# A change to a kernel

A Trainium2 kernel in raw Bass. Each change is traced through the code before it is run; then its result is given, and at the end why.

## The inputs

From the reference program:

~~~python
kernel_name = 'mk_decoder_postln_d2_seqx_r8_69ee01'
~~~

The reference program's inputs, by name, type and shape:

~~~text
x: float32 [32, 128, 128]
ctx_1024: float32 [32, 128, 128]
L0_attn_ln1_g: float32 [128]
L0_attn_ln1_b: float32 [128]
L0_attn_Wqkv: float32 [128, 384]
L0_attn_bqkv: float32 [384]
L0_attn_Wo: float32 [128, 128]
L0_attn_bo: float32 [128]
L0_attn_ln2_g: float32 [128]
L0_attn_ln2_b: float32 [128]
L0_attn_W1: float32 [128, 512]
L0_attn_b1: float32 [512]
L0_attn_W2: float32 [512, 128]
L0_attn_b2: float32 [128]
L0_xattn_W_Q: float32 [16, 128, 8]
L0_xattn_W_K: float32 [16, 128, 8]
L0_xattn_W_V: float32 [16, 128, 8]
L0_xattn_g_w: float32 [128, 128]
L0_xattn_g_b: float32 [128]
L0_xattn_out_w: float32 [128, 128]
L0_xattn_out_b: float32 [128]
L0_ffn_norm1_w: float32 [128]
L0_ffn_norm2_w: float32 [128]
L0_ffn_wq: float32 [128, 128]
L0_ffn_wk: float32 [128, 128]
L0_ffn_wv: float32 [128, 128]
L0_ffn_wo: float32 [128, 128]
L0_ffn_router_w: float32 [128, 8]
L0_ffn_sh_gate: float32 [128, 256]
L0_ffn_sh_up: float32 [128, 256]
L0_ffn_sh_down: float32 [256, 128]
L0_ffn_e_gate: float32 [8, 128, 256]
L0_ffn_e_up: float32 [8, 128, 256]
L0_ffn_e_down: float32 [8, 256, 128]
L1_attn_inW_f: float32 [512, 128]
L1_attn_convW_f: float32 [256, 1, 4]
L1_attn_convB_f: float32 [256]
L1_attn_xpW_f: float32 [40, 256]
L1_attn_dtW_f: float32 [256, 8]
L1_attn_dtB_f: float32 [256]
L1_attn_Alog_f: float32 [256, 16]
L1_attn_Dp_f: float32 [256]
L1_attn_outW_f: float32 [128, 256]
L1_attn_inW_b: float32 [512, 128]
L1_attn_convW_b: float32 [256, 1, 4]
L1_attn_convB_b: float32 [256]
L1_attn_xpW_b: float32 [40, 256]
L1_attn_dtW_b: float32 [256, 8]
L1_attn_dtB_b: float32 [256]
L1_attn_Alog_b: float32 [256, 16]
L1_attn_Dp_b: float32 [256]
L1_attn_outW_b: float32 [128, 256]
L1_xattn_W_Q: float32 [128, 128]
L1_xattn_W_K: float32 [128, 128]
L1_xattn_W_V: float32 [128, 128]
L1_xattn_W_O: float32 [128, 128]
L1_ffn_w_gate: float32 [384, 128]
L1_ffn_w_up: float32 [384, 128]
L1_ffn_w_down: float32 [128, 384]
~~~

## The kernel

This version passes the check below. Parts that the changes do not touch are left out, as marked.

~~~python
from contextlib import ExitStack
import numpy as np
import concourse.bass as bass
from concourse import mybir
ALU = mybir.AluOpType
ACT = mybir.ActivationFunctionType
F32 = mybir.dt.float32
BF16 = mybir.dt.bfloat16
U32 = mybir.dt.uint32
AX_X = mybir.AxisListType.X
B, T, D = 32, 128, 128
G = 4
NG = B // G
GT = G * T
BANK = 512
H, HD = 16, D // 16
QUAD = 32
NJ = T // QUAD
NK = H // NJ
# ... lines 20 to 30 left out
    def sb(self, name, shape, dt=F32):
        return self.stack.enter_context(self.nc.sbuf_tensor(f"{self.stage}_{name}", shape, dt))
    def ps(self, name, shape, dt=F32):
        return self.stack.enter_context(self.nc.psum_tensor(f"{self.stage}_{name}", shape, dt))
    def sem(self, name):
        semaphore = self.nc.alloc_semaphore(f"{self.stage}_{name}")
        COUNTED.append(semaphore)
        return semaphore
class Steps:
    def __init__(self, engine, sem, base=0, per_loop=0):
        self.engine, self.sem, self.base, self.n, self.per_loop = engine, sem, base, 0, per_loop
    def then(self, instruction):
        instruction.then_inc(self.sem, 1)
        self.n += 1
    def settle(self):
        self.engine.wait_ge(self.sem, self.base + self.n)
    def settle_apart(self, passed):
        self.settle()
        self.engine.sem_inc(passed, 1)
    def closed(self):
        assert self.n == self.per_loop, f"the loop's body has {self.n} steps"
# ... lines 52 to 54 left out
    steps.then(nc.vector.scalar_tensor_tensor(out=left, in0=out, scalar=-(q + 1.0), in1=largest, op0=ALU.mult, op1=ALU.add))
# ... lines 56 to 58 left out
    steps.then(nc.vector.scalar_tensor_tensor(out=out, in0=left, scalar=1.0 / q, in1=out, op0=ALU.mult, op1=ALU.add))
# ... lines 60 to 68 left out
def bn(ap, *dims):
    return bass.AP(ap.tensor, ap.offset, [ap.ap[0]] + [list(d) for d in dims])
def spread(ap, n):
    return bass.AP(ap.tensor, ap.offset, list(ap.ap) + [[0, n]])
def repeat(ap, n):
    return bass.AP(ap.tensor, ap.offset, [ap.ap[0], [0, n]] + list(ap.ap[1:]))
# ... lines 75 to 100 left out
    def root(self, nc, pool, c, n):
        pool.wait_ge(self.var_ready, n + 1)
        nc.gpsimd.tensor_tensor(self.rstd[:], self.var[:], c.minus_half[:], ALU.pow).then_inc(self.rstd_ready, 1)
    def apply(self, nc, dve, x, out, n, done):
        dve.wait_ge(self.rstd_ready, n + 1)
        for b in range(G):
            r = self.rstd[:, b:b + 1]
            if self.rms:
                nc.vector.tensor_scalar(out(b), x[:, b, :], r, None, ALU.mult).then_inc(done, 1)
            else:
                nc.vector.tensor_scalar(out(b), x[:, b, :], self.moments[:, b, 0:1], r, ALU.subtract, ALU.mult).then_inc(done, 1)
class Parts:
    SLOTS = 8
    ROWS = 7 * HD
    STEPS = 4
    HALF = 64
# ... lines 117 to 123 left out
        self.qT = m.sb("qT", [T, 2, H // 2, T], BF16)
        self.kT = m.sb("kT", [T, 2, H // 2, T], BF16)
# ... lines 126 to 162 left out
def all_steps(engine, before, step, after=2):
# ... lines 164 to 170 left out
def attention(nc, stage, x_all, y_all, c, p, rope):
    PAIRS, HALF, NS, SLOTS, RING = H // 2, 64, 3, 6, 3
    with ExitStack() as stack:
        m = Mem(nc, stack, stage)
        NP = 4 if rope else 2
        w_qk = m.sb("w_qk", [D, NP, D])
        w_v = m.sb("w_v", [D, D])
        w_o = m.sb("w_o", [D, D])
        gain = m.sb("gain", [D, 2])
        before = Norm(m, "before", rms=not rope)
# ... lines 181 to 187 left out
        v_wide = m.sb("v_wide", [T, 2, G, H, QUAD])
        top = m.sb("top", [T, 2, 2, PAIRS])
# ... lines 190 to 195 left out
        inv = m.sb("inv", [T, H])
        att = m.sb("att", [T, 2 * G, D])
        attT = m.sb("attT", [D, GT])
# ... lines 199 to 208 left out
        ps_s = m.ps("ps_s", [T, 2, NJ, T])
        ps_e = m.ps("ps_e", [T, 2, NJ, T])
        ps_o = m.ps("ps_o", [128, BANK])
        ps_u = m.ps("ps_u", [T, BANK])
        ps_r = m.ps("ps_r", [128, 2, BANK])
        loaded = m.sem("loaded")
# ... lines 215 to 217 left out
        filled = [m.sem(f"filled{bank}") for bank in range(2)]
        taken = [m.sem(f"taken{bank}") for bank in range(2)]
# ... lines 220 to 237 left out
        inv_ready = m.sem("inv_ready")
        att_ready = m.sem("att_ready")
        y_done = m.sem("y_done")
        dve_steps = m.sem("dve_steps")
        block = stack.enter_context(nc.Block())
        LAG_E, LAG_V, LAG_U, LAG_O, LEAD = 4, 5, 6, 2, 2
        FIRST, LAST = -LEAD * G, B + 2 * G
# ... lines 245 to 316 left out
        ALL_LOADED = 16 * p["n_loads"]
        @block.tensor
        def _(pe):
            def fill(key, emit):
                bank, n = AT[key]
                if n > 0:
                    pe.wait_ge(taken[bank], n)
                emit(ps_r[:, bank, :]).then_inc(filled[bank], 1)
            def turn_x(n):
                pe.wait_ge(xn_ready, (n + 1) * G)
                def emit(dst):
                    for b in range(G):
                        last = nc.tensor.transpose(dst[:, b * T:(b + 1) * T], xn[:, b, :], c.ident[:])
                    return last
                fill(("x", n), emit)
            def project(name, n, which):
                if which == 0:
                    bank, at = AT[("x", n)]
                    pe.wait_ge(taken[bank], at + 1)
                    if n == 0:
                        pe.wait_ge(loaded, ALL_LOADED)
                fill((name, n), lambda dst: nc.tensor.matmul(dst, w_qk[:, which, :], xnT[:, n % RING, :], start=True, stop=True))
            def values_in(n):
                def emit(dst):
                    for b in range(G):
                        last = nc.tensor.matmul(dst[:, b * D:(b + 1) * D], xnT[:, n % RING, b * T:(b + 1) * T], w_v[:], start=(b == 0), stop=(b == G - 1), skip_group_check=True)
                    return last
                fill(("v", n), emit)
# ... lines 345 to 382 left out
            def values(b):
# ... lines 384 to 409 left out
            def turn_att(n):
                pe.wait_ge(att_ready, (n + 1) * G)
                def emit(dst):
                    for b in range(G):
                        last = nc.tensor.transpose(dst[:, b * T:(b + 1) * T], att[:, n % 2 * G + b, :], c.ident[:])
                    return last
                fill(("a", n), emit)
            def output(n):
                bank, at = AT[("a", n)]
                pe.wait_ge(taken[bank], at + 1)
                def emit(dst):
                    for b in range(G):
                        last = nc.tensor.matmul(dst[:, b * D:(b + 1) * D], attT[:, b * T:(b + 1) * T], w_o[:], start=(b == 0), stop=(b == G - 1), skip_group_check=True)
                    return last
                fill(("o", n), emit)
# ... lines 425 to 590 left out
        def _(dve):
# ... lines 592 to 638 left out
            def add_x(n):
                bank, at = AT[("o", n)]
                dve.wait_ge(filled[bank], at + 1)
                rows = slice(n * G, (n + 1) * G)
                nc.vector.tensor_tensor(y_all[:, rows, :], ps_r[:, bank, :].rearrange("p (g d) -> p g d", g=G), x_all[:, rows, :], ALU.add).then_inc(taken[bank], 1)
# ... lines 644 to 674 left out
U = 2
def gelu_ffn(nc, stage, x_all, y_all, c, p):
    F = 4 * D
    KF = F // 128
    with ExitStack() as stack:
# ... lines 680 to 685 left out
        before = [Norm(m, f"before{u}") for u in range(U)]
        after = [Norm(m, f"after{u}") for u in range(U)]
# ... lines 688 to 691 left out
        total = m.sb("total", [T, U, G, D])
        ps_a = m.ps("ps_a", [D, U, GT])
        ps_h = m.ps("ps_h", [128, 4, GT])
        ps_y = m.ps("ps_y", [T, U, G, D])
        loaded = m.sem("loaded")
# ... lines 697 to 703 left out
        total_ready = m.sem("total_ready")
        x_ready = m.sem("x_ready")
        dve_steps = m.sem("dve_steps")
        pool_steps = m.sem("pool_steps")
        block = stack.enter_context(nc.Block())
        ALL_LOADED = 16 * 6
# ... lines 710 to 721 left out
        def _(pe):
            pe.wait_ge(loaded, ALL_LOADED)
            def turn(i):
                for u in range(U):
                    for b in range(G):
                        pe.wait_ge(yn_ready, (i * U + u) * G + b + 1)
                        last = nc.tensor.transpose(ps_a[:, u, b * T:(b + 1) * T], yn[:, u, b, :], c.ident[:])
                    last.then_inc(yn_turned, 1)
# ... lines 730 to 750 left out
        def _(act):
            act.wait_ge(loaded, ALL_LOADED)
            def copy_turned(i):
                for u in range(U):
                    act.wait_ge(yn_turned, i * U + u + 1)
                    nc.scalar.activation(ynT[:, u, :], ps_a[:, u, :], ACT.Identity, bias=gain[:, 1:2], scale=gain[:, 0:1]).then_inc(ynT_ready, 1)
# ... lines 757 to 785 left out
        def _(dve):
# ... lines 787 to 807 left out
            HALF = 2 * U * G
# ... lines 809 to 814 left out
def retention(nc, stage, x_all, ctx_dram, c, p):
    with ExitStack() as stack:
# ... lines 817 to 819 left out
        w_o = m.sb("w_o", [D, D])
# ... lines 821 to 825 left out
        xg = m.sb("xg", [T, G, D])
        ctx = m.sb("ctx", [T, G, D])
# ... lines 828 to 831 left out
        v_wide = m.sb("v_wide", [T, G, H, D])
# ... lines 833 to 843 left out
        after = Norm(m, "after")
        ps_s = m.ps("ps_s", [T, NJ, NK, T])
        ps_t = m.ps("ps_t", [T, 2, BANK])
        ps_a = m.ps("ps_a", [T, BANK])
        ps_o = m.ps("ps_o", [T, 3, D])
        loaded = m.sem("loaded")
        arrived = [m.sem(f"arrived{b}") for b in range(G)]
        padded = m.sem("padded")
# ... lines 852 to 860 left out
        scores_ready = m.sem("scores_ready")
# ... lines 862 to 871 left out
        x_ready = m.sem("x_ready")
        dve_steps = m.sem("dve_steps")
        pool_steps = m.sem("pool_steps")
        block = stack.enter_context(nc.Block())
        LOADS = ((w_qg[:, 0:D], p["w_q"]), (w_qg[:, D:2 * D], p["w_g"]), (w_kv[:, 0:D], p["w_k"]), (w_kv[:, D:2 * D], p["w_v"]),
                 (w_o[:], p["w_o"]), (b_g[:], all_rows(p["b_g"])), (b_o[:], all_rows(p["b_o"])),
                 (cos[:], p["cos"]), (sin[:], p["sin"]), (decay[:], p["decay"]))
        ALL_LOADED = 16 * len(LOADS)
# ... lines 880 to 899 left out
        def _(pe):
            pe.wait_ge(loaded, ALL_LOADED)
            def scores(i, b):
                pe.wait_ge(turn_taken, (i * G + b) * 2 + 2)
                if exists(i, b - 1):
                    pe.wait_ge(sim_ready, (i * G + b) * NJ)
                for two in range(NJ // 2):
                    for k in range(NK):
                        for j in (2 * two, 2 * two + 1):
                            r = slice(j % 2 * parts.HALF, j % 2 * parts.HALF + parts.ROWS)
                            pair = 2 * k + two
                            last = nc.tensor.matmul(ps_s[:, j, k, :], parts.kT[r, b % 2, pair, :], parts.qT[r, b % 2, pair, :],
                                                    start=(k == 0), stop=(k == NK - 1), skip_group_check=True)
                            if k == NK - 1:
                                last.then_inc(scores_ready, 1)
# ... lines 915 to 923 left out
            def values(i, b):
                for j in range(NJ):
                    pe.wait_ge(sim_ready, (i * G + b) * NJ + j + 1)
                    for k in range(NK):
                        h = head_at(j, k)
                        r = slice(k * QUAD, (k + 1) * QUAD)
                        last = nc.tensor.matmul(ps_o[r, 0, :], v_wide[:, b % G, h, r], sim[:, b % 2, j, k, :],
                                                start=(j == 0), stop=(j == NJ - 1), skip_group_check=True)
                last.then_inc(pv_ready, 1)
# ... lines 933 to 1018 left out
        def _(dve):
# ... lines 1020 to 1095 left out
            peeled, per_loop = steps.n, p["dve_steps"]
# ... lines 1097 to 1107 left out
def moe(nc, stage, x_all, y_all, c, p):
    E, F = 8, 256
    KF = F // 128
    ORDER = [E] + list(range(E))
    with ExitStack() as stack:
# ... lines 1113 to 1119 left out
        before = Norm(m, "before", rms=True)
        after = Norm(m, "after")
# ... lines 1122 to 1128 left out
        shifted = m.sb("shifted", [T, G, E])
# ... lines 1130 to 1134 left out
        at = m.sb("at", [T, G, 2])
# ... lines 1136 to 1149 left out
        loaded = m.sem("loaded")
# ... lines 1151 to 1165 left out
        exp_ready = m.sem("exp_ready")
# ... lines 1167 to 1169 left out
        x_ready = m.sem("x_ready")
        dve_steps = m.sem("dve_steps")
        passed = m.sem("passed")
        block = stack.enter_context(nc.Block())
        LOADS = ((w_gate[:, 0:E, :], p["e_gate"].rearrange("e d f -> d e f")), (w_gate[:, E, :], p["sh_gate"]),
# ... lines 1175 to 1178 left out
        ALL_LOADED = 16 * len(LOADS)
# ... lines 1180 to 1191 left out
        def _(pe):
            pe.wait_ge(loaded, ALL_LOADED)
            def turn(n):
                for b in range(G):
                    pe.wait_ge(yn_ready, n * G + b + 1)
                    last = nc.tensor.transpose(ps_a[:, b * T:(b + 1) * T], yn[:, b, :], c.ident[:])
                last.then_inc(yn_turned, 1)
# ... lines 1199 to 1238 left out
        def _(act):
            act.wait_ge(loaded, ALL_LOADED)
            def copy_turned(n, after_group):
                act.wait_ge(yn_turned, n + 1)
                if after_group is not None:
                    act.wait_ge(up_ready, (after_group + 1) * (NE * KF))
                nc.scalar.activation(ynT[:], ps_a[:], ACT.Copy, scale=gain[:, 0:1]).then_inc(ynT_ready, 1)
# ... lines 1246 to 1267 left out
            def group(i, more):
                at_i = bass.ds(i * G, G)
                nc.gpsimd.tensor_tensor(skip[:], x_all[:, at_i, :], y_all[:, at_i, :], ALU.add).then_inc(skip_ready, 1)
                if more:
                    before.root(nc, pool, c, i + 1)
                after.root(nc, pool, c, i)
# ... lines 1274 to 1278 left out
        def _(dve):
# ... lines 1280 to 1406 left out
            HEAD, per_loop = p["steps"]
# ... lines 1408 to 1419 left out
    def __init__(self, base, bank=0):
        self.base, self.bank, self.n = base, bank, 0
# ... lines 1422 to 1424 left out
def mamba(nc, stage, x_all, c, p):
    DT, N, R, W = 2, 16, D // 16, 4
    PAD = W - 1
    TP = T + PAD
    C2 = 2
    CH = N // C2
    S = CH * DT
    SLOTS = 4
# ... lines 1433 to 1436 left out
    with ExitStack() as stack:
# ... lines 1438 to 1448 left out
        xg = m.sb("xg", [T, G, D])
        xT = m.sb("xT", [D, 2, G, TP])
# ... lines 1451 to 1472 left out
        total = m.sb("total", [T, G, D])
        after = Norm(m, "after")
        ps_b = m.ps("ps_b", [128, 2, 2, C2, G // 2, T])
        ps_y = m.ps("ps_y", [128, 2, GT])
        ps_t = m.ps("ps_t", [128, 2, BANK])
        loaded = m.sem("loaded")
        prepared = m.sem("prepared")
        a_ready = m.sem("a_ready")
        group_in = m.sem("group_in")
        filled = m.sem("filled")
        taken = m.sem("taken")
# ... lines 1484 to 1500 left out
        total_ready = m.sem("total_ready")
        x_ready = m.sem("x_ready")
        dve_steps = m.sem("dve_steps")
        block = stack.enter_context(nc.Block())
        LOADS = []
# ... lines 1506 to 1519 left out
        ALL_LOADED = 16 * len(LOADS)
        PRO = 15
        PER = 2 * 10 + 2
        PREPARED = 5 + len(LOG1P_PAIRS) + 2 * DT
        ALL_TAKEN = 2
# ... lines 1525 to 1532 left out
        def fillings_before(d, s, more=True):
# ... lines 1534 to 1587 left out
        def _(pe):
            pe.wait_ge(loaded, ALL_LOADED)
            pe.wait_ge(prepared, PREPARED)
            def fill(f, emit):
                seq, bank = f.next()
                pe.wait_ge(taken, seq + 1)
                emit(ps_t[:, bank, :]).then_inc(filled, 1)
                return seq
            def turn_x(f, n):
                pe.wait_ge(group_in, n * 16 + 16)
                def emit(dst):
                    for b in range(G):
                        last = nc.tensor.transpose(dst[:, b * T:(b + 1) * T], xg[:, b, :], c.ident[:])
                    return last
# ... lines 1602 to 1614 left out
            def bc_dt(f, d):
                def emit(dst):
                    for t in range(DT):
                        last = nc.tensor.matmul(dst[0:R + 2 * N, :], w_bc[:, d, t, :], u[:, d, t, :], start=(t == 0), stop=(t == DT - 1))
                    return last
# ... lines 1620 to 1623 left out
            def b_columns(f, d):
                def emit(dst):
                    for at in range(G):
                        for t in range(DT):
                            for odd in range(2):
                                last = nc.tensor.matmul(dst[odd * HT:(odd + 1) * HT, at * N:(at + 1) * N], half_of(u, d, t, at, odd), w_bc[:, d, t, R:R + N],
                                                        start=(t == 0), stop=(t == DT - 1), skip_group_check=True)
                    return last
                fill(f, emit)
            def turn_du(f, d, t):
                def emit(dst):
                    for at in range(G):
                        for odd in range(2):
                            last = nc.tensor.matmul(dst[odd * HT:(odd + 1) * HT, at * 128:(at + 1) * 128], half_of(du, d, t, at, odd), c.ident[:],
                                                    start=True, stop=True, skip_group_check=True)
                    return last
# ... lines 1640 to 1670 left out
            def output(f, n, part):
# ... lines 1672 to 1767 left out
        def _(act):
# ... lines 1769 to 1773 left out
            def take(f, emit):
                seq, bank = f.next()
# ... lines 1776 to 1779 left out
            def copy_x(f):
                def emit(src):
                    src = src.rearrange("p (g t) -> p g t", g=G)
                    nc.scalar.copy(xT[:, 0, :, PAD:TP], src)
                    back = bn(src[:, 0, T - 1:T], (T, G), (-1, T))
                    return nc.scalar.copy(xT[:, 1, :, PAD:TP], back)
# ... lines 1786 to 1799 left out
            def softplus(f, steps, d, t, n):
# ... lines 1801 to 1803 left out
                if t == DT - 1:
                    act.wait_ge(taken, f.base + f.n + ALL_TAKEN)
# ... lines 1806 to 1866 left out
            steps = Steps(act, act_steps)
# ... lines 1868 to 1884 left out
        def _(pool):
            pool.memset(xT[:, :, :, 0:PAD], 0.0).then_inc(prepared, 1)
# ... lines 1887 to 1890 left out
            def spread_b(d, set_chunk):
                chunk = set_chunk % CH
                column = spread(b_col[:, d, :, chunk * C2:(chunk + 1) * C2], HT)
                one = bn(halves[:, 0:1], (0, G), (0, C2), (1, HT))
# ... lines 1895 to 1898 left out
            def group(i, more, first=False):
                for d in range(2):
                    head = d == 0 or more
                    for s in range(S):
# ... lines 1903 to 1905 left out
                        if s % DT == 0:
                            ahead = s // DT + DIAG_AHEAD
                            if ahead == CH and head:
                                pool.wait_ge(taken, taken_by(i, fillings_before(d, AT_BC + 1, more)))
# ... lines 1910 to 1916 left out
                        if s == AT_ROOT and d == 0 and not first:
                            after.root(nc, pool, c, i - 1)
            pool.wait_ge(prepared, PREPARED)
            pool.wait_ge(taken, 1 + 2 * DT + 2 + ALL_TAKEN)
# ... lines 1921 to 1927 left out
            after.root(nc, pool, c, NG - 1)
        @block.vector
        def _(dve):
            dve.wait_ge(loaded, ALL_LOADED)
            for d in range(2):
                nc.vector.tensor_tensor(w_tap[:, d, :, :], w_tap[:, d, :, :], repeat(w_in[:, d, 0:DT * 128], W), ALU.mult).then_inc(prepared, 1)
            nc.vector.tensor_tensor(halves[:], c.ident[:, 0:HT], c.ident[:, HT:T], ALU.add).then_inc(halves_made, 1)
# ... lines 1935 to 1952 left out
            def gating(d, n):
                dve.wait_ge(y_done, (n + 1) * CH)
                src = lambda t: t.rearrange("p r (g t) -> p (r g) t", g=G)
                dst = g[:, d, :, :, :].rearrange("p r g t -> p (r g) t") if d == 0 else bn(g[:, d, 0, 0, T - 1:T], (T, 2 * G), (-1, T))
                nc.vector.tensor_tensor(dst, src(ps_y[:]), src(sz[:, d, :, :]), ALU.mult).then_inc(g_ready, 1)
            def total_of(steps, n, copied):
                dve.wait_ge(taken, copied)
                nc.vector.tensor_tensor(total[:], half[:], x_all[:, bass.ds(n * G, G), :], ALU.add).then_inc(total_ready, 1)
                dve.wait_ge(total_ready, n + 1)
                after.take_moments(nc, steps, total[:])
            def finish(n):
                after.apply(nc, dve, total[:], lambda b: x_all[:, bass.ds(n * G + b, 1), :], n, x_ready)
                dve.wait_ge(x_ready, n * G + G)
            def group(i, more, steps, first=False):
                for d in range(2):
                    head = d == 0 or more
                    nd = 1 - d
                    for s in range(S):
# ... lines 1971 to 1979 left out
                        if head:
                            if s in AT_LOG:
                                log1p(steps, i * 2 + d + 1, s - AT_LOG[0])
                            if s == AT_LOG[-1]:
                                deltas(nd)
                        if d == 0 and not first:
                            if s == AT_TOTAL:
                                total_of(steps, i - 1, taken_by(i, fillings_before(0, AT_OUT + 1, more)))
                            if s == AT_FINISH:
                                finish(i - 1)
            HEAD = len(LOG1P_PAIRS)
            FIRST, per_loop = 2 * HEAD, 2 * HEAD + 2 * G
            steps = Steps(dve, dve_steps)
            for part in range(len(AT_LOG)):
                log1p(steps, 0, part)
            deltas(0)
            assert steps.n == HEAD
            steps = Steps(dve, dve_steps, HEAD)
            group(0, True, steps, first=True)
            assert steps.n == FIRST
            for i in range(1, NG - 1):
                steps = Steps(dve, dve_steps, i * per_loop + HEAD + FIRST - per_loop, per_loop)
                group(i, True, steps)
                steps.closed()
            steps = Steps(dve, dve_steps, (NG - 1) * per_loop + HEAD + FIRST - per_loop)
            group(NG - 1, False, steps)
            gating(1, NG * 2 - 1)
            total_of(steps, NG - 1, taken_by(NG - 1, fillings_before(1, S, False) + 1))
            finish(NG - 1)
def cross_attention(nc, stage, x_all, ctx_dram, c, p):
# ... lines 2010 to 2016 stand in the diff
        w_q = m.sb("w_q", [D, PADDED])
        w_k = m.sb("w_k", [D, PADDED])
        w_v = m.sb("w_v", [D, D])
        w_o = m.sb("w_o", [D, D])
        xg = m.sb("xg", [T, G, D])
        ctx = m.sb("ctx", [T, G, D])
        xT = m.sb("xT", [D, GT])
# ... lines 2024 to 2040 stand in the diff
        padded = m.sem("padded")
        filled = m.sem("filled")
        taken = m.sem("taken")
# ... lines 2044 to 2049 stand in the diff
        v_taken = m.sem("v_taken")
        values_ready = m.sem("values_ready")
        att_ready = m.sem("att_ready")
        out_ready = m.sem("out_ready")
        total_ready = m.sem("total_ready")
        x_ready = m.sem("x_ready")
        dve_steps = m.sem("dve_steps")
        block = stack.enter_context(nc.Block())
        LOADS = ((w_q[:, 0:D], p["w_q"]), (w_k[:, 0:D], p["w_k"]), (w_v[:], p["w_v"]), (w_o[:], p["w_o"]))
# ... lines 2059 to 2246 stand in the diff
    KF = F // 128
    PIECE = KF * GT
    RING = 4
    UP_EARLY = 5
    with ExitStack() as stack:
        m = Mem(nc, stack, stage)
        w_quant = m.sb("w_quant", [128, 3, F])
        w_T = m.sb("w_T", [128, 3, F])
        magic = m.sb("magic", [128, 2])
        amax_part = m.sb("amax_part", [128, 5])
        amax = m.sb("amax", [128, 5])
        scale = m.sb("scale", [128, 5])
        inv = m.sb("inv", [128, 5])
        inv_swish = m.sb("inv_swish", [128, 1])
        scale_both = m.sb("scale_both", [128, 1])
        amax_in = m.sb("amax_in", [128, 2, NG * KF])
        amax_left = m.sb("amax_left", [128, 2])
        amax_piece = m.sb("amax_piece", [128, 2, NG])
        xq = m.sb("xq", [T, 2, G, D])
        xqT = m.sb("xqT", [D, 2, GT])
        gate = m.sb("gate", [128, NG, KF, GT])
        up = m.sb("up", [128, NG, KF, GT])
        sig = m.sb("sig", [128, RING, PIECE])
        hidden = m.sb("hidden", [128, 2, KF, GT])
        total = m.sb("total", [T, 2, G, D])
        res = m.sb("res", [T, 2, G, D])
        after = [Norm(m, f"after{u}") for u in range(2)]
        ps_x = m.ps("ps_x", [128, 2, BANK])
        ps_f = m.ps("ps_f", [128, 2, KF, GT])
        loaded = m.sem("loaded")
# ... lines 2277 to 2300 left out
        total_ready = m.sem("total_ready")
        res_ready = m.sem("res_ready")
        stored = [m.sem(f"stored{u}") for u in range(2)]
        dve_steps = m.sem("dve_steps")
# ... lines 2305 to 2312 left out
        def _(sp):
            sp.dma_start(w_quant[:], c.w_rounded).then_inc(loaded, 16)
# ... lines 2315 to 2320 left out
        def _(pe):
            pe.wait_ge(loaded, 16)
            for n in range(3):
                for k in range(KF):
                    last = nc.tensor.transpose(ps_f[:, 0, n, k * 128:(k + 1) * 128], w_quant[:, n, k * 128:(k + 1) * 128], c.ident[:])
            last.then_inc(w_turned, 1)
            def turn_x(n):
                pe.wait_ge(xq_ready, n + 1)
                for b in range(G):
                    last = nc.tensor.transpose(ps_x[:, n % 2, b * T:(b + 1) * T], xq[:, n % 2, b, :], c.ident[:])
# ... lines 2331 to 2338 left out
            def project_down(n):
                pe.wait_ge(hidden_ready, n + 1)
                if n >= 2:
                    pe.wait_ge(total_ready, n - 1)
                for b in range(G):
                    for k in range(KF):
                        last = nc.tensor.matmul(ps_x[:, n % 2, b * D:(b + 1) * D], hidden[:, n % 2, k, b * T:(b + 1) * T], w_T[:, W_DOWN, k * 128:(k + 1) * 128],
                                                start=(b == 0 and k == 0), stop=(b == G - 1 and k == KF - 1), skip_group_check=True)
# ... lines 2347 to 2356 left out
        def _(act):
            act.wait_ge(w_turned, 1)
            nc.scalar.copy(w_T[:], ps_f[:, 0, :, 0:F]).then_inc(wT_ready, 1)
            def copy_x(n):
                act.wait_ge(xq_turned, n + 1)
                nc.scalar.copy(xqT[:, n % 2, :], ps_x[:, n % 2, :]).then_inc(xqT_ready, 1)
            def copy_ff(n):
                for w, dst in ((W_GATE, gate), (W_UP, up)):
                    for k in range(KF):
                        act.wait_ge(ff_ready, n * 2 * KF + w * KF + k + 1)
                        nc.scalar.copy(dst[:, n, k, :], ps_f[:, w, k, :]).then_inc(ff_taken, 1)
            def sigmoid(n):
# ... lines 2369 to 2374 left out
                nc.scalar.activation(s, s, ACT.Identity, bias=magic[:, 0:1], scale=65536.0).then_inc(sig_steps, 1)
                act.wait_ge(sig_steps, 2 * n + 2)
                nc.scalar.activation(s, s, ACT.Identity, bias=magic[:, 1:2]).then_inc(sig_ready, 1)
            def round_up(n):
                nc.scalar.activation(up_of(n), up_of(n), ACT.Identity, bias=magic[:, 0:1], scale=column_of(inv, A_UP)).then_inc(up_shifted, 1)
                act.wait_ge(up_shifted, n + 1)
                nc.scalar.activation(up_of(n), up_of(n), ACT.Identity, bias=magic[:, 1:2]).then_inc(up_ready, 1)
            def round_swish(n):
                nc.scalar.activation(gate_of(n), gate_of(n), ACT.Identity, bias=magic[:, 0:1], scale=inv_swish[:]).then_inc(swish_shifted, 1)
                act.wait_ge(swish_shifted, n + 1)
                nc.scalar.activation(gate_of(n), gate_of(n), ACT.Identity, bias=magic[:, 1:2]).then_inc(swish_rounded, 1)
            def round_hidden(n):
                if n >= 2:
                    act.wait_ge(down_ready, n - 1)
                nc.scalar.activation(hidden_of(n), gate_of(n), ACT.Identity, bias=magic[:, 0:1], scale=column_of(inv, A_OUT)).then_inc(hidden_shifted, 1)
# ... lines 2390 to 2411 left out
        def _(pool):
            for n, columns in enumerate((slice(A_X, A_X + 1), slice(A_UP, A_GATE + 1), slice(A_SWISH, A_SWISH + 1), slice(A_OUT, A_OUT + 1))):
                pool.wait_ge(part_ready, n + 1)
                nc.gpsimd.partition_all_reduce(amax[:, columns], amax_part[:, columns], 128, bass.bass_isa.ReduceOp.max).then_inc(amax_ready, 1)
            for n in range(NG):
                after[n % 2].root(nc, pool, c, n // 2)
        @block.vector
        def _(dve):
            steps = Steps(dve, dve_steps)
# ... lines 2421 to 2425 left out
            def round_x(n):
# ... lines 2427 to 2431 left out
                nc.vector.tensor_scalar(xq[:, n % 2, :, :], xq[:, n % 2, :, :], MAGIC, column_of(scale, A_X), ALU.subtract, ALU.mult).then_inc(xq_ready, 1)
            def measure(n):
                for w, src in ((W_GATE, gate), (W_UP, up)):
                    for k in range(KF):
                        dve.wait_ge(ff_taken, n * 2 * KF + w * KF + k + 1)
                        nc.vector.tensor_reduce(amax_in[:, 1 - w, n * KF + k:n * KF + k + 1], src[:, n, k, :], AX_X, ALU.max, apply_absolute_value=True).then_inc(ff_measured, 1)
            def round_gate(n):
                steps.then(nc.vector.tensor_scalar(gate_of(n), gate_of(n), column_of(inv, A_GATE), MAGIC, ALU.mult, ALU.add))
                steps.settle()
                nc.vector.tensor_scalar(gate_of(n), gate_of(n), MAGIC, column_of(scale, A_GATE), ALU.subtract, ALU.mult).then_inc(gate_ready, 1)
# ... lines 2442 to 2452 left out
            def add_x(n):
                u = n % 2
                dve.wait_ge(down_ready, n + 1)
                if n >= 2:
                    dve.wait_ge(res_ready, (n - 1) * G)
                nc.vector.scalar_tensor_tensor(out=total[:, u, :, :], in0=ps_x[:, u, :].rearrange("p (g d) -> p g d", g=G), scalar=column_of(scale, A_OUT),
                                               in1=x_all[:, n * G:(n + 1) * G, :], op0=ALU.mult, op1=ALU.add).then_inc(total_ready, 1)
                dve.wait_ge(total_ready, n + 1)
                after[u].take_moments(nc, steps, total[:, u, :, :])
# ... lines 2462 to 2506 left out
def build(nc, a, out):
    with ExitStack() as stack:
        m = Mem(nc, stack, "all")
        c = Consts()
        c.ident = m.sb("ident", [128, 128])
# ... lines 2512 to 2516 left out
        x_all = m.sb("x_all", [T, B, D])
        y_all = m.sb("y_all", [T, B, D])
        c.x_all, c.y_all = x_all, y_all
# ... lines 2520 to 2577 left out
def tables():
# ... lines 2579 to 2589 left out
    scale = (base[None, :] ** power).astype(f)
    ang = np.arange(T, dtype=f)[:, None] * (f(1.0) / f(10000.0) ** (np.arange(HD // 2, dtype=f) / f(HD // 2)))[None, :]
    both = []
# ... lines 2593 to 2615 left out
    orders = [n * D + order for n in range(2) for order in (straight, turned)]
# ... lines 2617 to 2639 left out
~~~

## The check

Each version is built for the chip and then run in the instruction-level simulator with its race detector on. The run must end, and the outputs must be finite and agree with the reference within bounds. A version can fail by a data race, a semaphore race, a deadlock, NaN or inf, wrong values, a read of memory that it has not written, or a refusal by the build. The simulator fills memory that was never written with NaN and refuses most reads of bytes that still belong to an earlier tile.

## Change 1, to the kernel above

~~~diff
--- before.py
+++ after.py
@@ -2010,7 +2010,9 @@
     XH, XD = 8, D // 8
     XK = XH // NJ
     PAIRS = G // 2
+    NP = NG * PAIRS
     N2 = 2 * T
+    E_SLOTS = 3
     with ExitStack() as stack:
         m = Mem(nc, stack, stage)
         PADDED = D + QUAD - XD
@@ -2024,17 +2026,17 @@
         ctxT = m.sb("ctxT", [D, GT])
         qT = m.sb("qT", [T, XK, GT])
         kT = m.sb("kT", [T, XK, GT])
-        v_wide = m.sb("v_wide", [T, G, XH, D])
-        e = m.sb("e", [T, PAIRS, XH, N2])
-        top = m.sb("top", [T, PAIRS, N2])
-        total_e = m.sb("total_e", [T, PAIRS, N2])
-        inv = m.sb("inv", [T, PAIRS, N2])
-        attT = m.sb("attT", [D, GT])
+        v_wide = m.sb("v_wide", [T, 2, G, XH, D])
+        e = m.sb("e", [T, E_SLOTS, XH, N2])
+        half_e = m.sb("half_e", [T, 2, XH // 2, N2])
+        top = m.sb("top", [T, 2, N2])
+        inv = m.sb("inv", [T, 2, N2])
+        attT = m.sb("attT", [D, PAIRS, N2])
         total = m.sb("total", [T, G, D])
         after = Norm(m, "after")
         ps_s = m.ps("ps_s", [T, NJ, XK, N2])
         ps_t = m.ps("ps_t", [T, 2, BANK])
-        ps_o = m.ps("ps_o", [T, BANK])
+        ps_o = m.ps("ps_o", [T, 2, N2])
         ps_y = m.ps("ps_y", [T, BANK])
         loaded = m.sem("loaded")
         group_in = m.sem("group_in")
@@ -2044,6 +2046,8 @@
         scores_ready = m.sem("scores_ready")
         shifted = m.sem("shifted")
         exp_ready = m.sem("exp_ready")
+        half_ready = m.sem("half_ready")
+        sum_ready = m.sem("sum_ready")
         inv_ready = m.sem("inv_ready")
         att_w_ready = m.sem("att_w_ready")
         v_filled = m.sem("v_filled")
@@ -2059,188 +2063,204 @@
         ALL_LOADED = 16 * len(LOADS)
         PER = 6
         ALL_TAKEN = 2
+        FIRST, LAST = -3, NP + 2 * PAIRS
+        pair_at = lambda n: 0 <= n < NP
+        group_at = lambda i: 0 <= i < NG
         @block.sync
         def _(sp):
+            for dst, src in ((xg, x_all), (ctx, ctx_dram)):
+                sp.dma_start(dst[:], src[:, 0:G, :]).then_inc(group_in, 16)
             for dst, src in LOADS:
                 sp.dma_start(dst, src).then_inc(loaded, 16)
-            for dst, src in ((xg, x_all), (ctx, ctx_dram)):
-                sp.dma_start(dst[:], src[:, 0:G, :]).then_inc(group_in, 16)
-            def next_group(i):
+            for i in range(1, NG):
+                sp.wait_ge(filled, (i - 1) * PER + 2)
                 for dst, src in ((xg, x_all), (ctx, ctx_dram)):
-                    sp.dma_start(dst[:], src[:, bass.ds(i * G, G), :]).then_inc(group_in, 16)
-            sp.wait_ge(filled, 2)
-            next_group(1)
-            for i in range(2, NG):
-                sp.wait_ge(filled, i * PER - PER + 2)
-                next_group(i)
+                    sp.dma_start(dst[:], src[:, i * G:(i + 1) * G, :]).then_inc(group_in, 16)
         @block.tensor
         def _(pe):
-            pe.wait_ge(loaded, ALL_LOADED)
-            pe.wait_ge(padded, 3)
-            def fill(seq, bank, emit):
+            def fill(seq, emit):
                 pe.wait_ge(taken, seq + 1)
-                emit(ps_t[:, bank, :]).then_inc(filled, 1)
+                emit(ps_t[:, seq % 2, :]).then_inc(filled, 1)
             def turn(src):
                 def emit(dst):
                     for b in range(G):
                         last = nc.tensor.transpose(dst[:, b * T:(b + 1) * T], src[:, b, :], c.ident[:])
                     return last
                 return emit
-            def turn_in(n, seq, bank):
-                pe.wait_ge(group_in, n * 32 + 32)
-                fill(seq, bank, turn(xg))
-                fill(seq + 1, 1 - bank, turn(ctx))
-            def project(seq, bank):
-                pe.wait_ge(taken, seq + 2 + ALL_TAKEN)
+            def turn_in(i):
+                pe.wait_ge(group_in, i * 32 + 32)
+                fill(i * PER, turn(xg))
+                fill(i * PER + 1, turn(ctx))
+            def project(i):
+                pe.wait_ge(taken, i * PER + 2 + ALL_TAKEN)
                 for o, (w, src) in enumerate(((w_q, xT), (w_q, xT), (w_k, ctxT), (w_k, ctxT))):
                     k = o % 2
-                    fill(seq + 2 + o, (bank + o) % 2, lambda dst: nc.tensor.matmul(dst, w[:, k * XD:k * XD + T], src[:], start=True, stop=True))
-            def values_in():
+                    fill(i * PER + 2 + o, lambda dst: nc.tensor.matmul(dst, w[:, k * XD:k * XD + T], src[:], start=True, stop=True))
+            def values_in(i):
+                if i >= 3:
+                    pe.wait_ge(total_ready, i - 2)
+                pe.wait_ge(taken, i * PER + 2 + ALL_TAKEN)
                 for b in range(G):
                     last = nc.tensor.matmul(ps_y[:, b * D:(b + 1) * D], ctxT[:, b * T:(b + 1) * T], w_v[:],
                                             start=(b == 0), stop=(b == G - 1), skip_group_check=True)
                 last.then_inc(v_filled, 1)
-            def scores(i, pair, first=False):
-                if not (first and pair == 0):
-                    pe.wait_ge(shifted, i * PAIRS + pair)
-                for n in range(2):
-                    t = slice((pair * 2 + n) * T, (pair * 2 + n + 1) * T)
+            def scores(n):
+                i, pair = n // PAIRS, n % PAIRS
+                if pair == 0:
+                    pe.wait_ge(taken, (i + 1) * PER + ALL_TAKEN)
+                if n > 0:
+                    pe.wait_ge(shifted, n)
+                for b in range(2):
+                    t = slice((pair * 2 + b) * T, (pair * 2 + b + 1) * T)
                     for k in range(XK):
                         for j in range(NJ):
                             r = slice(j * QUAD, j * QUAD + XD)
-                            last = nc.tensor.matmul(ps_s[:, j, k, n * T:(n + 1) * T], kT[r, k, t], qT[r, k, t],
-                                                    start=(n == 0 and k == 0), stop=(n == 1 and k == XK - 1), skip_group_check=True)
+                            last = nc.tensor.matmul(ps_s[:, j, k, b * T:(b + 1) * T], kT[r, k, t], qT[r, k, t],
+                                                    start=(b == 0 and k == 0), stop=(b == 1 and k == XK - 1), skip_group_check=True)
                 last.then_inc(scores_ready, 1)
-            def values(i, pair):
-                pe.wait_ge(att_w_ready, i * PAIRS + pair + 1)
-                for n in range(2):
-                    b = pair * 2 + n
+            def sum_heads(n):
+                pe.wait_ge(half_ready, n + 1)
+                if n > 0:
+                    pe.wait_ge(inv_ready, n)
+                if n >= 2:
+                    pe.wait_ge(att_ready, n - 1)
+                for j in range(XH // 2):
+                    last = nc.tensor.matmul(ps_o[:, 1, :], c.ident[:], half_e[:, n % 2, j, :], start=(j == 0), stop=(j == XH // 2 - 1), skip_group_check=True)
+                last.then_inc(sum_ready, 1)
+            def values(n):
+                i, pair = n // PAIRS, n % PAIRS
+                if pair == 0:
+                    pe.wait_ge(v_taken, i + 1)
+                pe.wait_ge(att_w_ready, n + 1)
+                if n > 0:
+                    pe.wait_ge(att_ready, n)
+                pe.wait_ge(inv_ready, min(n + 2, NP))
+                for b in range(2):
                     for at in range(XK):
                         for quad in range(NJ):
                             h = quad * XK + at
                             r = slice(quad * QUAD, (quad + 1) * QUAD)
-                            last = nc.tensor.matmul(ps_o[r, b * T:(b + 1) * T], v_wide[:, b, h, r], e[:, pair, h, n * T:(n + 1) * T],
-                                                    start=(b == 0 and at == 0), stop=(b == G - 1 and at == XK - 1), skip_group_check=True)
-                if pair == PAIRS - 1:
-                    last.then_inc(values_ready, 1)
+                            last = nc.tensor.matmul(ps_o[r, 0, b * T:(b + 1) * T], v_wide[:, i % 2, pair * 2 + b, h, r], e[:, n % E_SLOTS, h, b * T:(b + 1) * T],
+                                                    start=(b == 0 and at == 0), stop=(b == 1 and at == XK - 1), skip_group_check=True)
+                last.then_inc(values_ready, 1)
             def output(i):
-                pe.wait_ge(att_ready, i + 1)
+                pe.wait_ge(att_ready, (i + 1) * PAIRS)
+                pe.wait_ge(v_taken, min(i + 2, NG - 1) + 1)
+                if i > 0:
+                    pe.wait_ge(total_ready, i)
                 for b in range(G):
-                    last = nc.tensor.matmul(ps_y[:, b * D:(b + 1) * D], attT[:, b * T:(b + 1) * T], w_o[:],
+                    last = nc.tensor.matmul(ps_y[:, b * D:(b + 1) * D], attT[:, b // 2, b % 2 * T:(b % 2 + 1) * T], w_o[:],
                                             start=(b == 0), stop=(b == G - 1), skip_group_check=True)
                 last.then_inc(out_ready, 1)
-            def group(i, more, second=False):
-                first = isinstance(i, int) and i == 0
-                seq = i * PER + PER
-                pe.wait_ge(taken, seq + ALL_TAKEN)
-                scores(i, 0, first)
-                if not first:
-                    values(i - 1, 1)
-                if not first and not second:
-                    pe.wait_ge(total_ready, i - 1)
-                values_in()
-                if more:
-                    turn_in(i + 1, seq, 0)
-                pe.wait_ge(v_taken, i + 1)
-                if not first:
-                    output(i - 1)
-                scores(i, 1)
-                values(i, 0)
-                if more:
-                    project(seq, 0)
-            turn_in(0, 0, 0)
-            project(0, 0)
-            group(0, True)
-            group(1, True, second=True)
-            for i in range(2, NG - 1):
-                group(i, True)
-            group(NG - 1, False)
-            values(NG - 1, 1)
-            pe.wait_ge(total_ready, NG - 1)
-            output(NG - 1)
+            for n in range(FIRST, LAST + 1):
+                i, even = n // PAIRS, n % PAIRS == 0
+                if pair_at(n + 1):
+                    scores(n + 1)
+                if even and group_at(i - 2):
+                    output(i - 2)
+                if pair_at(n - 2):
+                    values(n - 2)
+                if even and group_at(i + 1):
+                    if i + 1 == 0:
+                        pe.wait_ge(loaded, ALL_LOADED)
+                        pe.wait_ge(padded, 4)
+                    project(i + 1)
+                if not even:
+                    if group_at(i + 1):
+                        values_in(i + 1)
+                    if group_at(i + 2):
+                        turn_in(i + 2)
+                if pair_at(n):
+                    sum_heads(n)
         @block.scalar
         def _(act):
             act.sem_inc(taken, ALL_TAKEN)
-            def copy_out(seq, bank, dst):
+            def copy_out(seq, dst):
                 act.wait_ge(filled, seq + 1)
-                nc.scalar.copy(dst, ps_t[:, bank, :]).then_inc(taken, 1)
-            def copy_turned(seq, bank):
-                copy_out(seq, bank, xT[:])
-                copy_out(seq + 1, 1 - bank, ctxT[:])
-            def copy_projected(seq, bank):
-                for o, dst in enumerate((qT[:, 0, :], qT[:, 1, :], kT[:, 0, :], kT[:, 1, :])):
-                    copy_out(seq + 2 + o, (bank + o) % 2, dst)
-            def exp(i, pair):
-                act.wait_ge(shifted, i * PAIRS + pair + 1)
-                nc.scalar.activation(e[:, pair, :, :], e[:, pair, :, :], ACT.Exp, scale=XD ** -0.5).then_inc(exp_ready, 1)
-            def copy_attention(i):
-                act.wait_ge(values_ready, i + 1)
-                nc.scalar.copy(attT[:], ps_o[:]).then_inc(att_ready, 1)
-            def group(i, more, first=False):
-                seq = i * PER + PER
-                exp(i, 0)
-                if not first:
-                    copy_attention(i - 1)
+                nc.scalar.copy(dst, ps_t[:, seq % 2, :]).then_inc(taken, 1)
+            def exp(n):
+                act.wait_ge(shifted, n + 1)
+                nc.scalar.activation(e[:, n % E_SLOTS, :, :], e[:, n % E_SLOTS, :, :], ACT.Exp, scale=XD ** -0.5).then_inc(exp_ready, 1)
+            def copy_attention(n):
+                act.wait_ge(values_ready, n + 1)
+                nc.scalar.copy(attT[:, n % PAIRS, :], ps_o[:, 0, :]).then_inc(att_ready, 1)
+            def copy_values(i):
                 act.wait_ge(v_filled, i + 1)
-                nc.scalar.copy(bn(v_wide[:, 0, 0, 0:1], (XH * D, G), (D + XD, XH), (1, XD)), ps_y[:].rearrange("p (g h d) -> p g h d", g=G, h=XH))\
+                nc.scalar.copy(bn(v_wide[:, i % 2, 0, 0, 0:1], (XH * D, G), (D + XD, XH), (1, XD)), ps_y[:].rearrange("p (g h d) -> p g h d", g=G, h=XH))\
                     .then_inc(v_taken, 1)
-                if more:
-                    copy_turned(seq, 0)
-                exp(i, 1)
-                if more:
-                    copy_projected(seq, 0)
-            act.wait_ge(padded, 3)
-            copy_turned(0, 0)
-            copy_projected(0, 0)
-            group(0, True, first=True)
-            for i in range(1, NG - 1):
-                group(i, True)
-            group(NG - 1, False)
-            copy_attention(NG - 1)
+            for n in range(FIRST, LAST + 1):
+                i, even = n // PAIRS, n % PAIRS == 0
+                if pair_at(n):
+                    exp(n)
+                if pair_at(n - 2):
+                    copy_attention(n - 2)
+                if even and group_at(i + 1):
+                    for o, dst in enumerate((qT[:, 0, :], qT[:, 1, :], kT[:, 0, :], kT[:, 1, :])):
+                        copy_out((i + 1) * PER + 2 + o, dst)
+                if not even:
+                    if group_at(i + 1):
+                        if i + 1 < 2:
+                            act.wait_ge(padded, 4)
+                        copy_values(i + 1)
+                    if group_at(i + 2):
+                        copy_out((i + 2) * PER, xT[:])
+                        copy_out((i + 2) * PER + 1, ctxT[:])
         @block.gpsimd
         def _(pool):
             pool.memset(w_q[:, D:PADDED], 0.0).then_inc(padded, 1)
             pool.memset(w_k[:, D:PADDED], 0.0).then_inc(padded, 1)
-            pool.memset(v_wide[:], 0.0).then_inc(padded, 1)
-            def group(i, first=False):
-                for pair in range(PAIRS):
-                    pool.wait_ge(inv_ready, i * PAIRS + pair + 1)
-                    nc.gpsimd.tensor_tensor(e[:, pair, :, :], e[:, pair, :, :], repeat(inv[:, pair, :], XH), ALU.mult).then_inc(att_w_ready, 1)
-                if not first:
-                    after.root(nc, pool, c, i - 1)
-            group(0, first=True)
-            for i in range(1, NG):
-                group(i)
-            after.root(nc, pool, c, NG - 1)
+            for slot in range(2):
+                pool.memset(v_wide[:, slot, :, :, :], 0.0).then_inc(padded, 1)
+            def add_half(n):
+                pool.wait_ge(exp_ready, n + 1)
+                if n >= 2:
+                    pool.wait_ge(sum_ready, n - 1)
+                nc.gpsimd.tensor_tensor(half_e[:, n % 2, :, :], e[:, n % E_SLOTS, 0:XH // 2, :], e[:, n % E_SLOTS, XH // 2:XH, :], ALU.add).then_inc(half_ready, 1)
+            def weigh(n):
+                pool.wait_ge(inv_ready, n + 1)
+                nc.gpsimd.tensor_tensor(e[:, n % E_SLOTS, :, :], e[:, n % E_SLOTS, :, :], repeat(inv[:, n % 2, :], XH), ALU.mult).then_inc(att_w_ready, 1)
+            for n in range(FIRST, LAST + 1):
+                i, even = n // PAIRS, n % PAIRS == 0
+                if pair_at(n):
+                    add_half(n)
+                if pair_at(n - 1):
+                    weigh(n - 1)
+                if not even and group_at(i - 2):
+                    after.root(nc, pool, c, i - 2)
         @block.vector
         def _(dve):
-            def pairs(steps, i):
-                for pair in range(PAIRS):
-                    dve.wait_ge(scores_ready, i * PAIRS + pair + 1)
-                    s = ps_s[:].rearrange("p j k n -> p (j k) n")
-                    steps.then(nc.vector.tensor_reduce(top[:, pair, :], s.rearrange("p h n -> p n h"), AX_X, ALU.max))
-                    steps.settle()
-                    nc.vector.tensor_tensor(e[:, pair, :, :], s, repeat(top[:, pair, :], XH), ALU.subtract).then_inc(shifted, 1)
-                    dve.wait_ge(exp_ready, i * PAIRS + pair + 1)
-                    steps.then(nc.vector.tensor_reduce(total_e[:, pair, :], e[:, pair, :, :].rearrange("p h n -> p n h"), AX_X, ALU.add))
-                    steps.settle()
-                    nc.vector.reciprocal(inv[:, pair, :], total_e[:, pair, :]).then_inc(inv_ready, 1)
-            def finish(steps, i):
+            steps = Steps(dve, dve_steps)
+            def shift(n):
+                dve.wait_ge(scores_ready, n + 1)
+                s = ps_s[:].rearrange("p j k n -> p (j k) n")
+                steps.then(nc.vector.tensor_reduce(top[:, n % 2, :], s.rearrange("p h n -> p n h"), AX_X, ALU.max))
+                steps.settle()
+                if n >= E_SLOTS:
+                    dve.wait_ge(values_ready, n - E_SLOTS + 1)
+                nc.vector.tensor_tensor(e[:, n % E_SLOTS, :, :], s, repeat(top[:, n % 2, :], XH), ALU.subtract).then_inc(shifted, 1)
+            def invert(n):
+                dve.wait_ge(sum_ready, n + 1)
+                if n >= 2:
+                    dve.wait_ge(att_w_ready, n - 1)
+                nc.vector.reciprocal(inv[:, n % 2, :], ps_o[:, 1, :]).then_inc(inv_ready, 1)
+            def add_x(i):
                 dve.wait_ge(out_ready, i + 1)
-                nc.vector.tensor_tensor(total[:], ps_y[:].rearrange("p (g d) -> p g d", g=G), x_all[:, bass.ds(i * G, G), :], ALU.add)\
-                    .then_inc(total_ready, 1)
+                if i > 0:
+                    dve.wait_ge(x_ready, i * G)
+                nc.vector.tensor_tensor(total[:], ps_y[:].rearrange("p (g d) -> p g d", g=G), x_all[:, i * G:(i + 1) * G, :], ALU.add).then_inc(total_ready, 1)
                 dve.wait_ge(total_ready, i + 1)
                 after.take_moments(nc, steps, total[:])
-                after.apply(nc, dve, total[:], lambda b: x_all[:, bass.ds(i * G + b, 1), :], i, x_ready)
-                dve.wait_ge(x_ready, i * G + G)
-            PAIR_STEPS, per_loop = 2 * PAIRS, 2 * PAIRS + 2 * G
-            pairs(Steps(dve, dve_steps), 0)
-            for i in range(1, NG):
-                steps = Steps(dve, dve_steps, i * per_loop + PAIR_STEPS - per_loop, per_loop)
-                pairs(steps, i)
-                finish(steps, i - 1)
-                steps.closed()
-            finish(Steps(dve, dve_steps, (NG - 1) * per_loop + PAIR_STEPS), NG - 1)
+            for n in range(FIRST, LAST + 1):
+                i, even = n // PAIRS, n % PAIRS == 0
+                if pair_at(n):
+                    shift(n)
+                if pair_at(n - 1):
+                    invert(n - 1)
+                if even and group_at(i - 3):
+                    after.apply(nc, dve, total[:], lambda b: x_all[:, (i - 3) * G + b:(i - 3) * G + b + 1, :], i - 3, x_ready)
+                if not even and group_at(i - 2):
+                    add_x(i - 2)
+            dve.wait_ge(x_ready, NG * G)
 MAGIC = 1.5 * 2.0 ** 23
 def quant_ffn(nc, stage, x_all, out_dram, c, p):
     F = 3 * 128
~~~

### Trace

1. The diff, in order.
 - Constants: `NP = 16`, `E_SLOTS = 3`.
 - SBUF: `v_wide` gets 2 slots, `e` 3 slots, `half_e` is new, `total_e` is gone, and `top`, `inv` and `attT` are indexed by pair parity.
 - PSUM: `ps_o` becomes [T, 2, 256], with values in half 0 and head sums in half 1.
 - Semaphores: `half_ready` and `sum_ready` are added. `padded` now counts to 4, and `values_ready` and `att_ready` count pairs.
 - SP: the group 0 loads go first, then one loop over groups.
 - PE, ACT, Pool and DVE: each gets one skewed loop, n = -3..20. PE sums heads with an identity matmul, Pool adds half the heads, and DVE inverts from PSUM.

2. Space. The growth per partition is `v_wide` +16 KiB, `e` +8, `half_e` +8, `total_e` -2, so 30 KiB. The stage's visible large buffers come to about 90 KiB, and `x_all` and `y_all` add 32. That is far below about 208 KiB. PSUM: `ps_s` 4 banks, `ps_t` 2, `ps_o` 2048 bytes = 1, `ps_y` 1, total 8. It fits.

3. First trips. With Python's floor division, n=-3 gives i=-2, odd, so `turn_in(0)`. n=-2 gives i=-1, even, so `project(0)`. n=-1 gives `scores(0)`, `values_in(0)`, `turn_in(1)`. n=0 gives `scores(1)`, `project(1)`, `sum_heads(0)`. `turn_in(0)` precedes the wait on `loaded`. It uses `xg`/`ctx` (`group_in` 32) and `c.ident`, which is not in LOADS but belongs to `build`. `project(0)` follows `loaded` and `padded` 4. Four memsets exist (w_q, w_k, two v slots), so that wait can be met.

4. `ps_t` ring. `fill(seq)` waits `taken >= seq+1`. The initial 2 makes this mean that copy seq-2 is done, and the bank is seq%2 on both sides. PE and ACT both take seq 0,1 | 2..5 | 6,7 | 8..11. `project(1)` waits 10, which is 2 + copies 0..7. `scores(2)` waits 14, which is 2 + copies 0..11. Both counts match.

5. Is `qT`/`kT`, with one slot, overwritten early? Group i+1's projection is at n=2i, after `scores(2i+1)` in the same trip. ACT's copy waits on `filled` from a later PE matmul, and the Trainium skill's TensorE page says matmuls complete in program order. Likewise `ctxT`: `values_in(i+1)` precedes `turn_in(i+2)` on PE. Closed.

6. Do PE, ACT and DVE meet in the single `ps_o` bank? Take pair 5.
 - `values(3)` at trip 5 waits `att_ready` 3 (copy 2 done) and `inv_ready` 5 (invert 4 done).
 - `sum_heads(5)` waits `inv_ready` 5 and `att_ready` 4 (copy 3 done).
 - `invert(5)` waits `sum_ready` 6, hence after copy 3.
 - ACT's copy 4 waits for `values(4)`, which waits `inv_ready` 6, hence after invert 5.
 PE, ACT and DVE strictly alternate. At the end, `values(14)` and `values(15)` both wait `min(n+2, 16)` = 16, which is the total of inverts. Closed on PE's side by `pe.wait_ge(inv_ready, n)`, `pe.wait_ge(inv_ready, min(n + 2, NP))`, `pe.wait_ge(att_ready, n)` and `pe.wait_ge(att_ready, n - 1)`.

7. Accumulation bits in that bank. `sum_heads` starts at j==0 and adds j=1..3 with nothing between. `values` starts on each quadrant at b=0, at=0. For b=1, at=0 the columns' bits are clear, so it overwrites, and at=1 adds. The groups never interleave. A start clears bits and not data, and the other half has been read by then anyway.

8. `ps_y`. PE order is vi(0) at -1, vi(1) at 1, vi(2) at 3, out(0) at 4, vi(3) at 5, out(1) at 6. out(0) waits `v_taken` 3, and vi(3) waits `total_ready` 1. vi(1) overwrites the bank that `copy_values(0)` reads, with no `v_taken` wait. It waits `taken` 10, which needs copy seq 7. On ACT, trip -1 runs `copy_values(0)` and then copies 6 and 7. vi(2) waits 16, needing copy 13, issued after `copy_values(1)`. The skill's PSUM page calls the ScalarE queue strict FIFO. That orders execution, though it does not separately spell out ACT completion order. The bank also cannot be refilled until a later ACT copy has completed. This reading closes the question with a small reserve.

9. `v_wide` slot i%2. `copy_values(i)` at ACT trip 2i-1 follows `copy_attention(2i-3)`, which waits `values_ready` 2i-2, the last reader of group i-2. `attT`: ACT's copy 2k+2 waits for `values(2k+2)`, and PE issues `output(k)` just before it in trip 2k+4. Closed.

10. `e`, `half_e`, `inv`, `top`. `shift(n)` waits `values_ready` n-2, so pair n-3 is consumed. `add_half(n)` waits `sum_ready` n-1 for its slot. `weigh(n)` waits `inv_ready` n+1, which follows the half-add through `sum_heads`. `invert(n)` waits `att_w_ready` n-1, so `weigh(n-2)` is done. `top` slot n%2 is free because `scores(n)` waited `shifted` n. The half-add forms h and h+4, and four identity matmuls add the rest, so each (partition, column) holds the sum over 8 heads as `total_e` did. Pool touches only SBUF here, and DVE's reciprocal has one PSUM input, so the operands are legal.

11. Deadlock, middle odd trip n=7 (i=3).
 - PE: `scores(8)` needs `shifted` 8 = `shift(7)`, which needs `values(4)` from PE trip 6. `values(5)` needs `inv_ready` 7 = `invert(6)`, whose sum is from trip 6. `values_in(4)` needs `total_ready` 2 = `add_x(1)`, whose `output(1)` is from PE trip 6.
 - DVE trip 7: `shift(7)`, `invert(6)`, `add_x(1)`. The last needs `x_ready` 4 from `apply(0)` at trip 6, whose root is at Pool trip 5, fed by `add_x(0)` at DVE trip 5.
 - ACT trip 7: `exp(7)`, `copy_attention(5)`, `copy_values(4)`, and the turned copies of group 5, in the order PE supplies them.
 Even trip 6: `output(1)` needs `att_ready` 4 (ACT trip 5), `v_taken` 4 (trip 5) and `total_ready` 1 (DVE trip 5). All point backward.

12. Last trips. `values(15)` at 17, `output(7)` at 18 with `v_taken` 8, `add_x(7)` and root 7 at 19, `apply(7)` at 20 = LAST. The final wait of 32 is met by 8×4 increments. SP's last wait is `filled` 38 for group 7, produced by `turn_in(6)`.

13. `total`, `rstd`, `x_all`. `add_x(i)` waits `x_ready` 4i, so `apply(i-1)` has finished before `total`, the moments or `rstd` change. SP reads group i of `x_all` long before `apply(i)` writes it. `group_in` counts both loads, and the next two start only after both turns. The bodies of `take_moments` are left out, but its calls keep one Steps count on one engine, starting at 0.

14. Weighing. No cycle, unwritten read or miscount was found. The riskiest new access is the shared `ps_o` bank, closed by the `inv_ready`/`att_ready` waits of step 6. The remaining reserve is vi(1) and vi(2) leaning on ACT order (step 8). The forecast is a pass.

Verdict before the run: it passes the check (chance of passing: 84 in 100).

### Result

The version passed the check. It also gave the right result on a Trainium2 chip.

## Why change 1 passed

A near version failed with a data race:

~~~text
PsumBankConflict: PSUM bank conflict (core 0): PE WRITE(xat_ps_y) and the earlier DVE READ(xat_ps_y) both use PSUM bank 7, partitions 0-31, and nothing orders them: the earlier instruction is DVE instruction #2878 and engine PE is only synchronized with DVE instructions through #2877.
Prior Instruction I-28440 : DVE TensorTensor wait:S[xat_x_ready]>=20 out=[dt.float32@xat_total_set:[[512, 128], [1, 512]]] in=[dt.float32@xat_ps_y_set:[[512, 128], [1, 512]], dt.float32@all_x_all_set+2560:[[4096, 128], [1, 512]]] op=AluOpType.add  update:S[xat_total_ready]++1
[cut]
~~~

From that version to this one:

~~~diff
--- before.py
+++ after.py
@@ -2147,4 +2147,6 @@
                 pe.wait_ge(att_ready, (i + 1) * PAIRS)
                 pe.wait_ge(v_taken, min(i + 2, NG - 1) + 1)
+                if i > 0:
+                    pe.wait_ge(total_ready, i)
                 for b in range(G):
                     last = nc.tensor.matmul(ps_y[:, b * D:(b + 1) * D], attT[:, b // 2, b % 2 * T:(b % 2 + 1) * T], w_o[:],
@@ -2259,5 +2261,4 @@
                 if not even and group_at(i - 2):
                     add_x(i - 2)
-            after.apply(nc, dve, total[:], lambda b: x_all[:, (NG - 1) * G + b:(NG - 1) * G + b + 1, :], NG - 1, x_ready)
             dve.wait_ge(x_ready, NG * G)
 MAGIC = 1.5 * 2.0 ** 23
~~~

The weak place is `ps_y`, one bank that `values_in`, `output`, `copy_values` and `add_x` share. `output(i)` refills it, so `add_x(i-1)` must have finished reading.

For i = 1..5 this is already ordered: PE issues `values_in(i + 2)` at trip 2i+3, just before `output(i)` at trip 2i+4, and it waits `total_ready` i. No `values_in` is left after `values_in(7)` at trip 13, which waits only for 5. Then `output(5)`, `output(6)` and `output(7)` come at trips 14, 16 and 18. Their `v_taken` wait stays at 8. In `output`, `pe.wait_ge(total_ready, i)` orders the last two.

The near version lacks that wait. Its message names the DVE add that waits `x_ready` >= 20 and reads `all_x_all_set+2560`: that is `add_x(5)`, since 5·4 = 20 and 20·128 = 2560. The unordered PE write to `xat_ps_y` is likely `output(6)`; the message does not print that instruction.

The rule comes from the message and from the Trainium skill's PSUM page: two engines on one bank and quadrant need an order. The near version's second `after.apply` for group NG - 1 repeats what the loop does at n = 20. It is not tied to the message, and its effect alone was not run.

The trace in hindsight. The forecast was right. Step 14 rests the pass on step 6, whose count for `ps_o` recounts correctly, and on step 8 for `ps_y`. Step 8 stops at out(1), however, and tests no case after `values_in(7)`. Step 12 walks the last trips but names only `v_taken` 8 for `output(7)`, and omits its `total_ready` 7. So the place where the near version broke was never closed, although step 11 quoted the same wait for `output(1)`. The reserve about `values_in(1)` and `values_in(2)` leaning on ACT order is settled for the checker, which accepted it, and the chip gave the right result. Step 13 rests partly on the left-out body of `take_moments`.

To carry over. When a skewed software pipeline shares one PSUM bank between two kinds of PE fill, check the drain trips on their own: once one kind of fill has run out, the waits it carried cover no read later than the count that its last fill waited for.
